# A change to a kernel

A Trainium2 kernel in Tile for eight cores. Each change is traced through the code before it is run; then its result is given, and at the end why.

## The reference

~~~python
import numpy as np
import jax
import jax.numpy as jnp
def _softmax(x, axis=-1):
    return jax.nn.softmax(x, axis=axis)
def _gelu(x):
    return jax.nn.gelu(x, approximate=True)
def _silu(x):
    return jax.nn.silu(x)
def _sigmoid(x):
    return jax.nn.sigmoid(x)
def _layernorm(x, axis=-1, eps=1e-05):
    m = jnp.mean(x, axis=axis, keepdims=True)
    v = jnp.var(x, axis=axis, keepdims=True)
    return (x - m) / jnp.sqrt(v + eps)
def _scatter_add(tgt, idx, src, axis=0):
    return tgt.at[idx].add(src)
def _segment_sum(src, seg, n):
    return jax.ops.segment_sum(src, seg, n)
kernel_name = 'mk_seq_postln_d1_jaxref_r4_0c6e3d'
def setup_float32(seed: int=0):
    np.random.seed(seed)
    _w = jnp.asarray
    def _L0_attn_setup():
        import jax, jax.numpy as jnp
        import numpy as np
        import math
        DIM = 256
        HEADS = 16
        HEAD_DIM = DIM // HEADS
        B, N = (1, 1024)
        key = jax.random.key(0)
        k1, k2, k3, k4 = jax.random.split(key, 4)
        content = jax.random.normal(k1, (B, N, DIM), dtype=jnp.float32)
        Wq = jnp.eye(DIM, dtype=jnp.float32) + 0.02 * jax.random.normal(k2, (DIM, DIM), dtype=jnp.float32)
        Wk = jnp.eye(DIM, dtype=jnp.float32) + 0.02 * jax.random.normal(k3, (DIM, DIM), dtype=jnp.float32)
        Wv = jnp.eye(DIM, dtype=jnp.float32) + 0.02 * jax.random.normal(k4, (DIM, DIM), dtype=jnp.float32)
        return {'content': content, 'Wq': Wq, 'Wk': Wk, 'Wv': Wv}
    _L0_attn_in = _L0_attn_setup()
    def _L0_ffn_setup():
        import jax, jax.numpy as jnp
        import numpy as np
        import math
        DMODEL = 256
        DFF = 1024
        NUM_EXPERTS = 8
        TOPK = 2
        CAP_FACTOR = 1.25
        EPS = 1.1920929e-07
        def _trunc_normal(key, shape, fan_in, scale=1.0):
            std = scale * (1.0 / fan_in) ** 0.5
            return jax.random.truncated_normal(key, -2.0, 2.0, shape, jnp.float32) * std
        key = jax.random.key(0)
        ks = jax.random.split(key, 5)
        return {'x': jax.random.normal(ks[0], (2, 512, DMODEL), jnp.float32), 'router_weight': _trunc_normal(ks[1], (NUM_EXPERTS, DMODEL), DMODEL), 'ff_pre_act_weight': _trunc_normal(ks[2], (NUM_EXPERTS, DFF, DMODEL), DMODEL), 'gate_weight': _trunc_normal(ks[3], (NUM_EXPERTS, DFF, DMODEL), DMODEL), 'ff_post_act_weight': _trunc_normal(ks[4], (NUM_EXPERTS, DMODEL, DFF), DFF)}
    _L0_ffn_in = _L0_ffn_setup()
    _d = {'L0_attn_content': _L0_attn_in['content'], 'L0_attn_Wq': _L0_attn_in['Wq'], 'L0_attn_Wk': _L0_attn_in['Wk'], 'L0_attn_Wv': _L0_attn_in['Wv'], 'L0_ffn_router_weight': _L0_ffn_in['router_weight'], 'L0_ffn_ff_pre_act_weight': _L0_ffn_in['ff_pre_act_weight'], 'L0_ffn_gate_weight': _L0_ffn_in['gate_weight'], 'L0_ffn_ff_post_act_weight': _L0_ffn_in['ff_post_act_weight']}
    _x0 = _d['L0_attn_content']
    _d['L0_attn_content'] = jax.random.normal(jax.random.fold_in(jax.random.key(0), 1), (2, 2048, 256), dtype=_x0.dtype)
    del _x0
    return _d
def reference_float32(L0_attn_content, L0_attn_Wq, L0_attn_Wk, L0_attn_Wv, L0_ffn_router_weight, L0_ffn_ff_pre_act_weight, L0_ffn_gate_weight, L0_ffn_ff_post_act_weight):
    def _L0_attn_ref(content, Wq, Wk, Wv):
        import jax, jax.numpy as jnp
        import numpy as np
        import math
        DIM = 256
        HEADS = 16
        HEAD_DIM = DIM // HEADS
        B, N = (1, 1024)
        b, n, d = content.shape
        Q = (content @ Wq).reshape(b, n, HEADS, HEAD_DIM)
        K = (content @ Wk).reshape(b, n, HEADS, HEAD_DIM)
        V = (content @ Wv).reshape(b, n, HEADS, HEAD_DIM)
        scores = jnp.einsum('bqhd,bkhd->bhqk', Q, K) / math.sqrt(HEAD_DIM)
        alpha = jax.nn.softmax(scores, axis=-1)
        causal = jnp.tril(jnp.ones((n, n), dtype=bool))
        alpha = jnp.where(causal, alpha, jnp.zeros((), dtype=alpha.dtype))
        Y = jnp.einsum('bhqk,bkhd->bqhd', alpha, V).reshape(b, n, d)
        return Y
    def _L0_ffn_ref(x, router_weight, ff_pre_act_weight, gate_weight, ff_post_act_weight):
        import jax, jax.numpy as jnp
        import numpy as np
        import math
        DMODEL = 256
        DFF = 1024
        NUM_EXPERTS = 8
        TOPK = 2
        CAP_FACTOR = 1.25
        EPS = 1.1920929e-07
        def _trunc_normal(key, shape, fan_in, scale=1.0):
            std = scale * (1.0 / fan_in) ** 0.5
            return jax.random.truncated_normal(key, -2.0, 2.0, shape, jnp.float32) * std
        orig_shape = x.shape
        h = x.reshape(-1, DMODEL)
        T = h.shape[0]
        logits = jnp.einsum('th,eh->te', h, router_weight)
        probs = jax.nn.softmax(logits.astype(jnp.float32), axis=-1)
        topk_probs, selected = jax.lax.top_k(probs, TOPK)
        topk_probs = topk_probs / jnp.maximum(topk_probs.sum(-1, keepdims=True), EPS)
        flat_tokens = jnp.repeat(jnp.arange(T), TOPK)
        flat_experts = selected.reshape(-1)
        flat_weights = topk_probs.reshape(-1)
        A = T * TOPK
        capacity = max(1, math.ceil(CAP_FACTOR * A / NUM_EXPERTS))
        weight_order = jnp.argsort(-flat_weights, stable=True)
        grouped_order = jnp.argsort(flat_experts[weight_order], stable=True)
        sort_order = weight_order[grouped_order]
        se = flat_experts[sort_order]
        st = flat_tokens[sort_order]
        sw = flat_weights[sort_order]
        counts = jnp.bincount(se, length=NUM_EXPERTS)
        offsets = jnp.cumsum(counts) - counts
        slot = jnp.arange(A) - offsets[se]
        keep = slot < capacity
        sw = jnp.where(keep, sw, 0.0)
        token_wsum = jnp.zeros(T, jnp.float32).at[st].add(sw)
        kept_w = sw / jnp.maximum(token_wsum[st], EPS)
        FC = NUM_EXPERTS * capacity
        dispatch = jnp.where(keep, se * capacity + slot, FC)
        expert_inputs = jnp.zeros((FC + 1, DMODEL), x.dtype).at[dispatch].set(h[st])
        expert_inputs = expert_inputs[:FC].reshape(NUM_EXPERTS, capacity, DMODEL)
        pre = jnp.einsum('ech,edh->ecd', expert_inputs, ff_pre_act_weight)
        gate = jnp.einsum('ech,edh->ecd', expert_inputs, gate_weight)
        expert_out = jnp.einsum('ecd,ehd->ech', pre * jax.nn.silu(gate), ff_post_act_weight)
        eo_flat = jnp.concatenate([expert_out.reshape(FC, DMODEL), jnp.zeros((1, DMODEL), x.dtype)], axis=0)
        updates = eo_flat[dispatch] * kept_w.astype(x.dtype)[:, None]
        out = jnp.zeros((T, DMODEL), x.dtype).at[st].add(updates)
        return out.reshape(orig_shape)
    x = L0_attn_content
    x = _layernorm(x + _L0_attn_ref(x, L0_attn_Wq, L0_attn_Wk, L0_attn_Wv), axis=-1)
    x = _layernorm(x + _L0_ffn_ref(x, L0_ffn_router_weight, L0_ffn_ff_pre_act_weight, L0_ffn_gate_weight, L0_ffn_ff_post_act_weight), axis=-1)
    return x
_drawn_inputs = setup_float32
def setup_float32(seed=0):
    import zlib
    import numpy as np
    out = dict(_drawn_inputs(seed))
    spreads = {}
    factors = {}
    for name, (base, spread) in spreads.items():
        noise = np.random.default_rng([zlib.crc32(name.encode()), seed]).standard_normal(out[name].shape)
        drawn = base * np.exp(spread * noise) if base else spread * noise
        out[name] = jnp.asarray(drawn.astype(out[name].dtype))
    for name, factor in factors.items():
        out[name] = (out[name] * factor).astype(out[name].dtype)
    return out
def setup_inputs():
    return {k: jnp.asarray(v).astype(jnp.bfloat16) for k, v in setup_float32(0).items()}
def reference(**inputs):
    out = reference_float32(**{k: v.astype(jnp.float32) for k, v in inputs.items()})
    return jax.tree.map(lambda v: v.astype(jnp.bfloat16), out)
~~~

## The kernel

This version passes the check below. Parts that the changes do not touch are left out, as marked.

~~~python
import ml_dtypes
import numpy as np
import concourse.bass as bass
import concourse.tile as tile
from concourse import mybir
AF = mybir.ActivationFunctionType
ALU = mybir.AluOpType
AX = mybir.AxisListType
F32 = mybir.dt.float32
BF16 = mybir.dt.bfloat16
I32 = mybir.dt.int32
U32 = mybir.dt.uint32
N = 2048
D = 256
NH = 16
HD = 16
E = 8
DFF = 1024
NQ = 512
CHUNKS = (256, 256)
SLOTS = {256: 104, 128: 64}
W = 104
CF = 216
KCLAMP = 7.0
SHIFT = 65.0
LIM = 140.0
CLAMP = 5.9
REC_MAX = 1e30
CAP = 1280.0
EPS_LN = 1e-5
EPS = 1.1920929e-07
GROUPS = [list(range(8))]
def input_shard_spec():
    e = (("core_a", "core_b", "hbm"), None, None)
    return {
        "L0_attn_content": ("core_a", None, None),
        "L0_ffn_ff_pre_act_weight": e,
        "L0_ffn_gate_weight": e,
        "L0_ffn_ff_post_act_weight": e,
    }
def _consts():
    cb = np.zeros((128, 512 + W), np.float32)
    cb[:, 0:128] = np.eye(128)
    cb[:, 128:256] = np.triu(np.ones((128, 128)), 1)
    cb[:, 256:384] = 1.0
    cb[:, 384:384 + W] = np.arange(1, W + 1)[None]
    cb[:, 384 + W:] = np.kron(np.eye(4), np.ones((32, 32)))
    cf = np.zeros((128, CF), np.float32)
    cf[:, 0:128] = np.eye(128)
    cf[:, 128:136] = np.arange(8)[None]
    for h in range(4):
        cf[32 * h + 16, 136] = 1.0
        for i in range(17):
            cf[32 * h + i, 144 + 17 * (h // 2) + i] = 1.0
        cf[32 * h:32 * h + 32, 178 + h % 2] = 1.0
        cf[32 * h + 16, 180 + h % 2] = -4 * SHIFT
    cf[:, 185:193] = CAP
    cf[:, 184] = CLAMP
    cf[:, 199] = -CLAMP
    for h in range(4):
        a = h % 2
        cf[32 * h:32 * h + 16, 200 + 2 * a] = CLAMP
        cf[32 * h:32 * h + 16, 201 + 2 * a] = -CLAMP
        cf[32 * h + 16, 200 + 2 * a:202 + 2 * a] = -4 * SHIFT
        cf[32 * h + 16, 184] = 1e9
        cf[32 * h + 16, 199] = 1.0
    cf[:, 204] = CLAMP
    cf[:, 205:208] = KCLAMP
    cf[:, 208] = -KCLAMP
    for h in range(4):
        cf[32 * h + 16, 208] = 1.0
    k = np.arange(128)[:, None]
    i = np.arange(32)[None]
    mk = np.stack([(k <= 4 * i + c) for c in range(4)]).astype(np.float32)
    b = ml_dtypes.bfloat16
    cq = np.zeros((8, 128, 8), np.float32)
    for c in range(8):
        for t in range(4):
            cq[c, :, t] = 4 * (128 * t + np.arange(128)) + c % 4
            cq[c, :, 4 + t] = cq[c, :, t] + 2048 * (c // 4)
    return cb.astype(b), cf, mk.astype(b), cq
def kernel(tc, ins, outs):
    nc = tc.nc
    out = outs[0]
    content = ins["L0_attn_content"]
    cbn, cfn, mkn, cqn = _consts()
    cb_d = nc.inline_tensor(cbn, name="const_b")
    cf_d = nc.inline_tensor(cfn, name="const_f")
    mk_d = nc.inline_tensor(mkn, name="const_m")
    cq_d = nc.inline_tensor(cqn, name="const_q")
    from contextlib import ExitStack
    with ExitStack() as st:
        cst = st.enter_context(tc.sbuf_pool(name="cst", bufs=1))
        sb = st.enter_context(tc.sbuf_pool(name="sb", bufs=1))
        early_st = ExitStack()
        early = early_st.enter_context(tc.sbuf_pool(name="early", bufs=1))
        pY = st.enter_context(tc.psum_pool(name="pY", bufs=1))
        pM = st.enter_context(tc.psum_pool(name="pM", bufs=3))
        mp_st = ExitStack()
        ps_st = ExitStack()
        pS = ps_st.enter_context(tc.psum_pool(name="pS", bufs=2))
        def psum(name):
            return pM.tile([128, 512], F32, name=name, tag="m")
        def psum_b(name):
            return pM.tile([128, 1024], BF16, name=name, tag="m")
        ET = mybir.EngineType
        man0 = tc.manual_schedule(engines={ET.PE, ET.Activation, ET.DVE, ET.Pool, ET.SP})
        man0.__enter__()
        cb = cst.tile([128, 512 + W], BF16, name="cb")
        cf = cst.tile([128, CF], F32, name="cf")
        mk = cst.tile([128, 32], BF16, name="mk")
        xn = early.tile([128, 16, D], BF16, name="xn")
        xq = sb.tile([128, 4, D], BF16, name="xq")
        wn = {k: cst.tile([128, 2, D], BF16, name="wn" + k) for k in "qkv"}
        def load_x(eng, a):
            eng.dma_start(out=xn[:, 4 * a:4 * a + 4, :],
                          in_=content[0, 512 * a:512 * a + 512, :].rearrange("(t p) d -> p t d", p=128))
        def load_wn(eng, k):
            eng.dma_start(out=wn[k][:], in_=ins["L0_attn_W" + k].rearrange("(t p) d -> p t d", p=128))
        load_x(nc.sync, 0)
        pid = nc.sync.partition_id()
        xq_src = content[0].rearrange("(t p c) d -> c p t d", c=4, p=128)
        nc.sync.dma_start(out=xq[:], in_=xq_src[bass.ds(pid % 4, 1)].rearrange("o p t d -> (o p) t d"))
        nc.scalar.dma_start(out=cb[:], in_=cb_d[:])
        load_wn(nc.scalar, "k")
        load_wn(nc.scalar, "q")
        load_x(nc.sync, 1)
        load_wn(nc.scalar, "v")
        nc.sync.dma_start(out=mk[:], in_=mk_d[bass.ds(pid % 4, 1)].rearrange("o p i -> (o p) i"))
        nc.gpsimd.dma_start(out=cf[:], in_=cf_d[:])
        load_x(nc.sync, 2)
        load_x(nc.sync, 3)
        rw = cst.tile([8, D], BF16, name="rw")
        nc.gpsimd.dma_start(out=rw[:], in_=ins["L0_ffn_router_weight"][:, :])
        idb = cb[:, 0:128]
        utri = cb[:, 128:256]
        ones = cb[:, 256:384]
        iota1 = cb[:, 384:384 + W]
        idf = cf[:, 0:128]
        iota8 = cf[:, 128:136]
        kbias = cf[:, 136:137]
        limit = cf[0:1, 185:199]
        blk = cb[:, 384 + W:512 + W]
        sel2 = cf[:, 178:180]
        NSS = 3
        ss = cst.tile([128, NSS, 2], F32, name="ss")
        kmx = cst.tile([128, 4, 4], F32, name="kmx")
        kq = cst.tile([128, 4], F32, name="kq")
        qmx = cst.tile([128, 8], F32, name="qmx")
        prod = cst.tile([128, NSS], BF16, name="prod")
        recs = cst.tile([128, 64], F32, name="recs")
        wp = {k: cst.tile([128, 2, 4, 4, 32], BF16, name="wp" + k) for k in "kq"}
        for k in "kq":
            nc.vector.memset(wp[k][:], 0.0)
        warm = cst.tile([128, 1], F32, name="warm")
        nc.vector.memset(warm[:], 0.0)
        nc.scalar.activation(warm[:], warm[:], AF.Exp)
        def pad_w(k):
            nc.vector.tensor_copy(wp[k][:, :, :, :, 0:HD], wn[k][:].rearrange("p t (g h e) -> p t g h e", g=4, h=4))
        vaug = sb.tile([128, 16, NH, HD + 1], BF16, name="vaug")
        nc.gpsimd.memset(vaug[:, :, :, HD:HD + 1], 1.0)
        v0 = cst.tile([128, 32], BF16, name="v0")
        nc.gpsimd.memset(v0[:], 0.0)
        nc.gpsimd.memset(v0[:, HD:HD + 1], 1.0)
        zz = cst.tile([128, 512], BF16, name="zz")
        nc.vector.memset(zz[:], 0.0)
        xT = early.tile([128, 2, N], BF16, name="xT")
        xqT = early.tile([128, 2, NQ], BF16, name="xqT")
        def xpose(src, dst, t0, nt=4):
            ps = psum_b("xt_ps")
            pv = ps[:, 0:256 * nt].rearrange("p (k t c) -> p k t c", k=2, t=nt)
            for t in range(nt):
                for k in range(2):
                    nc.tensor.transpose(pv[:, k, t, :], src[:, t0 + t, 128 * k:128 * k + 128], idb)
            nc.vector.tensor_copy(dst[:, :, 128 * t0:128 * t0 + 128 * nt],
                                  ps[:, 0:256 * nt].rearrange("p (k n) -> p k n", k=2))
        KT = [sb.tile([128, N], BF16, name=f"KT{g}") for g in range(4)]
        QT = [[sb.tile([128, NQ], BF16, name=f"QT{a}{g}") for g in range(4)] for a in range(2)]
        def absmax(o, i):
            nc.vector.tensor_reduce(out=o, in_=i, op=ALU.max, axis=AX.X, apply_absolute_value=True)
        def bound2(col):
            ps = psum("b_ps")
            nc.tensor.matmul(ps[:, 0:1], lhsT=blk, rhs=prod[:, col:col + 1], start=True, stop=True)
            nc.vector.scalar_tensor_tensor(out=ss[:, col, :], in0=ps[:, 0:1].broadcast_to([128, 2]), scalar=4 * LIM / KCLAMP, in1=sel2,
                                           op0=ALU.is_le, op1=ALU.mult)
        def proj_q(g, c0=0, n=NQ):
            ps = psum("q_ps")
            for k in range(2):
                nc.tensor.matmul(ps[:, 0:n], lhsT=wp["q"][:, k, g].rearrange("p h e -> p (h e)"), rhs=xqT[:, k, c0:c0 + n],
                                 start=(k == 0), stop=(k == 1))
            if g == 0:
                for a in range(2):
                    nc.vector.tensor_scalar(out=QT[a][g][:, c0:c0 + n], in0=ps[:, 0:n], scalar1=cf[:, 200 + 2 * a:201 + 2 * a],
                                            scalar2=cf[:, 201 + 2 * a:202 + 2 * a], op0=ALU.min, op1=ALU.max)
                return
            qs = sb.tile([128, NQ], BF16, name="qs", tag="qs")
            nc.vector.tensor_copy(qs[:], ps[:])
            absmax(prod[:, g - 1:g], qs[:])
            return qs
        def fin_q(g, qs):
            for a in range(2):
                nc.gpsimd.tensor_scalar(out=QT[a][g][:], in0=qs[:], scalar1=ss[:, g - 1, a:a + 1],
                                        scalar2=cf[:, 180 + a:181 + a], op0=ALU.mult, op1=ALU.add)
        def proj_k(g, a):
            ps = psum("k_ps")
            sl = slice(512 * a, 512 * a + 512)
            for k in range(2):
                nc.tensor.matmul(ps[:], lhsT=wp["k"][:, k, g].rearrange("p h e -> p (h e)"), rhs=xT[:, k, sl],
                                 start=(k == 0), stop=(k == 1))
            if g == 0:
                nc.vector.tensor_scalar(out=KT[g][:, sl], in0=ps[:], scalar1=CLAMP, scalar2=cf[:, 199:200],
                                        op0=ALU.min, op1=ALU.max)
            else:
                nc.vector.tensor_scalar(out=KT[g][:, sl], in0=ps[:], scalar1=KCLAMP, scalar2=cf[:, 208:209],
                                        op0=ALU.min, op1=ALU.max)
            bg.done.add(("k", g, a))
        def clamped():
            for a in range(2):
                absmax(qmx[:, a:a + 1], QT[a][0][:])
                yield -1
            for g in range(4):
                for a in range(4):
                    absmax(kmx[:, g, a:a + 1], KT[g][:, 512 * a:512 * a + 512])
                    yield -1
            nc.vector.tensor_reduce(out=kq[:], in_=kmx[:], op=ALU.max, axis=AX.X)
            nc.vector.tensor_reduce(out=qmx[:, 2:3], in_=qmx[:, 0:2], op=ALU.max, axis=AX.X)
            nc.vector.tensor_tensor(out=kq[:], in0=kq[:], in1=cf[:, 204:208], op=ALU.is_ge)
            nc.vector.tensor_reduce(out=kmx[:, 0, 0:1], in_=kq[:], op=ALU.max, axis=AX.X)
            yield -1
        def proj_v(kp):
            ps = psum("v_ps")
            for t in range(2):
                kt = 2 * kp + t
                for k in range(2):
                    nc.tensor.matmul(ps[:, D * t:D * t + D], lhsT=xT[:, k, 128 * kt:128 * kt + 128],
                                     rhs=wn["v"][:, k, :], start=(k == 0), stop=(k == 1))
            nc.vector.tensor_copy(vaug[:, 2 * kp:2 * kp + 2, :, 0:HD],
                                  ps[:].rearrange("p (t h e) -> p t h e", t=2, h=NH))
        mine = early.tile([128, 6144], BF16, name="mine")
        every = sb.tile([128, 8, 6144], BF16, name="every")
        def load_w():
            tl = []
            for nm in ("ff_pre_act", "gate"):
                t = early.tile([128, 8, D], BF16, name="wl" + nm)
                nc.sync.dma_start(out=t[:], in_=ins[f"L0_ffn_{nm}_weight"][0].rearrange("(t p) d -> p t d", p=128))
                tl.append(t)
            t = early.tile([128, 2, DFF], BF16, name="wpost")
            nc.sync.dma_start(out=t[:], in_=ins["L0_ffn_ff_post_act_weight"][0].rearrange("(t p) d -> p t d", p=128))
            tl.append(t)
            return tl
        def weight_steps(pre, gate, post):
            for m, t in enumerate((pre, gate)):
                for k in range(2):
                    ps = psum_b("w_ps")
                    for a in range(8):
                        nc.tensor.transpose(ps[:, 128 * a:128 * a + 128], t[:, a, 128 * k:128 * k + 128], idb)
                    nc.vector.tensor_copy(mine[:, 2048 * m + 1024 * k:2048 * m + 1024 * k + 1024], ps[:])
                    yield 1024
            for a2 in range(2):
                ps = psum_b("w_ps")
                pv = ps[:].rearrange("p (a k c) -> p a k c", a=4, k=2)
                for a in range(4):
                    for k in range(2):
                        nc.tensor.transpose(pv[:, a, k, :], post[:, k, 128 * (4 * a2 + a):128 * (4 * a2 + a) + 128], idb)
                nc.vector.tensor_copy(mine[:, 4096 + 1024 * a2:4096 + 1024 * a2 + 1024], ps[:])
                yield 1024
            with tc.collective(replica_groups=GROUPS, shared_outs=[every[:]], sems=1) as cc:
                (recv,) = cc.sems
                inc = cc.remote_dma_broadcast_einops(every[:], mine[:], remote_sem=recv, repeat="R p f -> S p R f")
                cc.wait_inc(recv, inc, acquire=[every[:]])
            yield 1
        w_pre = every[:, :, 0:2048].rearrange("p e (k f) -> p e k f", k=2)
        w_gate = every[:, :, 2048:4096].rearrange("p e (k f) -> p e k f", k=2)
        w_post = every[:, :, 4096:6144].rearrange("p e (k f) -> p e k f", k=8)
        rwf = cst.tile([8, D], F32, name="rwf")
        rwT = cst.tile([128, 2, 8], BF16, name="rwT")
        def router_w():
            ps = psum("rw_ps")
            for k in range(2):
                nc.tensor.transpose(ps[:, 8 * k:8 * k + 8], rwf[:, 128 * k:128 * k + 128], idf[0:8, 0:8])
            nc.vector.tensor_copy(rwT[:].rearrange("p k e -> p (k e)"), ps[:, 0:16])
        class Background:
            def __init__(self):
                self.gens = []
                self.idle = 0
                self.credit = 0
                self.light = False
                self.hook = 0
                self.later = []
                self.done = set()
            def step(self):
                while self.gens:
                    try:
                        return next(self.gens[0])
                    except StopIteration:
                        self.gens.pop(0)
                return None
            def ensure(self, key):
                while key not in self.done:
                    assert self.step() is not None, key
            def run(self, budget):
                self.hook += 1
                if budget:
                    due = [f for h, f in self.later if h <= self.hook]
                    self.later = [(h, f) for h, f in self.later if h > self.hook]
                    for f in due:
                        budget -= f() or 0
                if self.idle:
                    self.idle -= 1
                    return
                if not budget and not self.light:
                    return
                self.credit = min(self.credit + budget, budget + 300)
                if self.light:
                    self.credit = max(self.credit, 1)
                while self.credit > 0:
                    c = self.step()
                    if c is None:
                        self.credit = 0
# ... lines 320 to 326 left out
            def flush_later(self):
                for _, f in self.later:
                    f()
                self.later = []
        bg = Background()
        NCHK = len(CHUNKS)
        C0 = [sum(CHUNKS[:j]) for j in range(NCHK)]
        Z = [sb.tile([128, CHUNKS[j] // 128, D], F32, name=f"z{j}") for j in range(NCHK)]
        cur = {}
        y_acc = pY.tile([128, 2, 256], F32, name="y")
        nc.vector.memset(y_acc[:], 0.0)
        def emit_qk(j, g, u, a):
            ch = CHUNKS[j]
            s_ = pS.tile([128, 2, 2, ch], F32, name="s", tag="s")
            for b in range(2):
                kt = 2 * u + b
                for i in range(2):
                    r = 64 * i
                    nc.tensor.matmul(s_[:, i, b, :], lhsT=KT[g][r:r + 64, 128 * kt:128 * kt + 128],
                                     rhs=QT[a][g][r:r + 64, C0[j]:C0[j] + ch], start=True, stop=True,
                                     skip_group_check=True)
            return s_
        def emit_exp(j, s_):
            p = sb.tile([128, 2, 2, CHUNKS[j]], BF16, name="p", tag="p", bufs=5)
            nc.scalar.activation(p[:], s_[:], AF.Exp, scale=0.25)
            return p
        def emit_mask(j, u, p):
            pms = {}
            for b in range(2):
                lo = 32 * (2 * u + b) - C0[j]
                if 0 <= lo < CHUNKS[j]:
                    pm = sb.tile([128, 2, 32], BF16, name="pm", tag="pm", bufs=8)
                    nc.vector.tensor_tensor(out=pm[:], in0=p[:, :, b, lo:lo + 32],
                                            in1=mk[:].unsqueeze(1).broadcast_to([128, 2, 32]), op=ALU.mult)
                    pms[b] = pm
            return pms
        def emit_pv(j, g, u, a, p, first):
# ... lines 364 to 373 left out
            for b in range(2):
                for i in range(2):
                    r = 32 * (2 * i + b)
                    if nden[b] < ch:
                        nc.tensor.matmul(y[r:r + HD + 1, a, nden[b]:ch], lhsT=vaug[:, 2 * u + b, 4 * g + a + 2 * i, :],
                                         rhs=p[:, i, b, nden[b]:ch], start=first and not nden[b], stop=False,
                                         tile_position=(0, r), skip_group_check=True)
        def emit_mixed(j, g, u, a, pms):
            y = y_acc
            for b in pms:
                lo = 32 * (2 * u + b) - C0[j]
                for i in range(2):
                    r = 32 * (2 * i + b)
                    nc.tensor.matmul(y[r:r + HD, a, lo:lo + 32], lhsT=vaug[:, 2 * u + b, 4 * g + a + 2 * i, 0:HD],
                                     rhs=pms[b][:, i, :], start=False, stop=False, tile_position=(0, r),
                                     skip_group_check=True)
        def emit_quad_end(j, g):
            ch, nt = CHUNKS[j], CHUNKS[j] // 128
            y = y_acc
            ys = sb.tile([128, 2, ch], F32, name="ys", tag="ys", bufs=1)
            nc.vector.tensor_copy(ys[:], y[:, :, 0:ch])
            def rest():
# ... lines 396 to 400 left out
                yt = sb.tile([128, nt, 4, HD + 1], F32, name="yt", tag="yt", bufs=2)
                pair = ptv.rearrange("p t a (i b e) -> p t a i b e", i=2, b=2)
                even = sb.tile([128, nt, 4, HD + 1], F32, name="yte", tag="yte", bufs=2)
                ytv = yt[:].rearrange("p t (i a) e -> p t i a e", i=2)
                evv = even[:].rearrange("p t (i a) e -> p t i a e", i=2)
                for a in range(2):
                    nc.vector.tensor_scalar(out=evv[:, :, :, a, :], in0=pair[:, :, a, :, 0, 0:HD + 1], scalar1=1e-36,
                                            scalar2=None, op0=ALU.add)
                for a in range(2):
                    nc.vector.tensor_tensor(out=ytv[:, :, :, a, :], in0=pair[:, :, a, :, 1, 0:HD + 1], in1=evv[:, :, :, a, :],
                                            op=ALU.add)
                rec = recs[:, 32 * j + 8 * g:32 * j + 8 * g + 8].rearrange("p (t h o) -> p t h o", t=nt, o=1)
                nc.vector.reciprocal(rec, yt[:, :, :, HD:HD + 1])
                zs = Z[j][:, :, 64 * g:64 * g + 64]
                nc.vector.tensor_tensor(out=zs.rearrange("p t (h e) -> p t h e", h=4), in0=yt[:, :, :, 0:HD],
                                        in1=rec.broadcast_to([128, nt, 4, HD]), op=ALU.mult)
                t0 = C0[j] // 128
                nc.vector.tensor_tensor(out=zs, in0=zs, in1=xq[:, t0:t0 + nt, 64 * g:64 * g + 64], op=ALU.add)
                return 1000
            return rest
        def layernorm(z, nt, outs_, j, tail=False):
            mv = mp.tile([128, nt, 2], F32, name="mv", tag=f"mv{j}", bufs=2)
            stt = mp.tile([128, nt, 6], F32, name="stt", tag=f"stt{j}", bufs=2)
# ... lines 424 to 428 left out
            v = mp.tile([128, nt], F32, name="lnv", tag=f"lnv{j}", bufs=2)
            nc.vector.tensor_scalar(out=v[:], in0=mv[:, :, 1], scalar1=EPS_LN, scalar2=None, op0=ALU.add)
            sh = mp.tile([128, nt], I32, name="lnsh", tag=f"lnsh{j}", bufs=2)
            nc.vector.tensor_scalar(out=sh[:], in0=v[:].bitcast(I32), scalar1=1, scalar2=None, op0=ALU.logical_shift_right)
            y = mp.tile([128, nt], F32, name="lny", tag=f"lny{j}", bufs=2)
            nc.vector.tensor_scalar(out=y[:].bitcast(I32), in0=sh[:], scalar1=-1.0, scalar2=float(0x5F1FFFF9),
                                    op0=ALU.mult, op1=ALU.add)
            for it, (c1, c2) in enumerate(((-0.703952253, 1.68191391), (-0.5, 1.5))):
                a = mp.tile([128, nt], F32, name="lna", tag=f"lna{j}", bufs=2)
                nc.vector.tensor_tensor(out=a[:], in0=y[:], in1=y[:], op=ALU.mult)
                b = mp.tile([128, nt], F32, name="lnb", tag=f"lnb{j}", bufs=2)
                nc.vector.scalar_tensor_tensor(out=b[:], in0=a[:], scalar=c1, in1=v[:], op0=ALU.mult, op1=ALU.mult)
                y2 = mp.tile([128, nt], F32, name="lny", tag=f"lny{j}", bufs=2)
# ... lines 442 to 445 left out
            if tail:
                nb = mp.tile([128, nt], F32, name="lnn", tag=f"lnn{j}", bufs=2)
# ... lines 448 to 457 left out
        def flag_send():
            pay = mp.tile([128, 14], BF16, name="pay")
            nc.vector.memset(pay[:, 13:14], 0.0)
            cnt = mp.tile([128, 2, 8], F32, name="cnt")
            top = mp.tile([128, 4], F32, name="top")
# ... lines 463 to 473 left out
            pall = mp.tile([128, 8, 14], BF16, name="pall")
# ... lines 475 to 478 left out
        def flag_calc():
            ps = psum("f_ps")
            nc.tensor.matmul(ps[0:1, 0:112], lhsT=ones[:, 0:1], rhs=state["pall"][:].rearrange("p r f -> p (r f)"),
                             start=True, stop=True)
            tot = mp.tile([1, 14], F32, name="tot")
            nc.vector.tensor_reduce(out=tot[:], in_=ps[0:1, 0:112].rearrange("p (r f) -> p f r", r=8), op=ALU.add, axis=AX.X)
            nc.vector.tensor_tensor(out=tot[:], in0=tot[:], in1=limit, op=ALU.is_gt)
            fl = mp.tile([1, 1], I32, name="fl")
            nc.vector.tensor_reduce(out=fl[:], in_=tot[:], op=ALU.max, axis=AX.X)
            state["flag"] = fl
            return 100
        state = {}
        FFN = 1
        def moe(j, A):
# ... lines 493 to 495 left out
            def bank(name):
                return tailp["p"].tile([128, 512], F32, name=name, tag="t") if "p" in tailp and name in ("g_ps", "p_ps", "gp_ps") else psum(name)
            def bank_b(name):
                return psum_b(name)
            def evac(o, i, act=True):
                if "p" in tailp and act:
                    nc.scalar.copy(o, i)
                else:
                    nc.vector.tensor_copy(o, i)
            def T(shape, dt, name, bufs=1):
                tag = {"z2": "x1T", "GW": "G", "x1l": "ob"}.get(name, name)
                shared = tag in ("GWT", "eo", "h", "th", "u", "ob", "x1T")
                return mp.tile(shape, dt, name=f"{name}_{j}", tag=f"{tag}{ch if shared else 'j%d' % j}", bufs=bufs)
# ... lines 509 to 585 left out
            G = T([128, nt, 8, Wc], BF16, "G")
# ... lines 587 to 594 left out
            wgen = weights()
            next(wgen)
            if A == 2:
                yield -1
# ... lines 599 to 605 left out
            XE = T([128, 2, 8, Wc], BF16, "XE")
# ... lines 607 to 615 left out
            GWT = T([Wc, nt, 8, 128], BF16, "GWT")
            GW = T([128, nt, 8, Wc], BF16, "GW")
            def gw_build(t, e0):
                for e in range(e0, e0 + 4):
                    nc.gpsimd.tensor_scalar(out=GW[:, t, e, :], in0=iota1[:, 0:Wc], scalar1=pos[:, t, e:e + 1],
                                            scalar2=wt[:, t, e:e + 1], op0=ALU.is_equal, op1=ALU.mult)
            def gw_t(t):
                ps = bank_b("gw_ps")
                for e in range(8):
                    nc.tensor.transpose(ps[0:Wc, 128 * e:128 * e + 128], GW[:, t, e, :], idb)
                evac(GWT[:, t].rearrange("p e c -> p (e c)"), ps[0:Wc, :])
                return 1024
            side = []
            for t in range(nt):
                for e0 in (0, 4):
                    side.append(lambda t=t, e0=e0: gw_build(t, e0))
                    if A == 2:
                        side += [lambda: 1] * 3
            if A > 2:
                side += [lambda: 1] * 4
            for t in range(nt):
                side.append(lambda t=t: gw_t(t))
            if A > 2:
                side += [flag_send] + [lambda: 1] * 5 + [flag_calc]
            eo = T([Wc, 8, D], BF16, "eo")
            hs = {}
# ... lines 642 to 657 left out
            def post(e, hf):
                if hf == 0:
                    hs["op"] = bank("eo_ps")
                op, h = hs["op"], hs[e]
                for a in range(4 * hf, 4 * hf + 4):
                    nc.tensor.matmul(op[0:Wc, 0:D], lhsT=h[:, a, :], rhs=w_post[:, e, a, :], start=(a == 0), stop=(a == 7))
                if hf:
                    hs["n"] = e + 1
                    evac(eo[:, e, :], op[0:Wc, 0:D])
            cp = y_acc if A > 2 else None
            cdone = [0]
            def combine(upto):
                for e in range(cdone[0], upto):
                    for t in range(nt):
                        nc.tensor.matmul(cp[:, t, :], lhsT=GWT[:, t, e, :], rhs=eo[:, e, :], start=(e == 0 and t == 0),
                                         stop=(e == 7), skip_group_check=True)
                cdone[0] = upto
            yield FFN
            for e in range(8):
                for a0 in range(0, 8, A):
# ... lines 678 to 688 left out
                    if pend:
                        finish_round(*pend.pop(0))
                    pend.append((e, a0, gp, pp))
                    yield 4 * A * Wc
                    if side and not (e == 0 and a0 == 0):
# ... lines 694 to 721 left out
            rc = mp.tile([128, nt, 8, D], BF16, name=f"rc{j}", tag=f"rc{ch}", bufs=1)
            store(j, ob, rc, nt)
            yield 1
        def slow():
            def ptail(name):
                return tailp["p"].tile([128, 512], F32, name=name, tag="t")
            def run(gen):
                for _ in gen:
                    pass
            T = lambda shape, dt, name, bufs=1: mp.tile(shape, dt, name="s_" + name, bufs=bufs)
# ... lines 732 to 742 left out
            for a in range(4):
                xb = ap.tile([128, 4, D], BF16, name="xb")
                nc.sync.dma_start(out=xb[:], in_=content[0, 512 * a:512 * a + 512, :].rearrange("(t p) d -> p t d", p=128))
                xtb = ap.tile([128, 2, 512], BF16, name="xtb")
                xpose(xb, xtb, 0)
                for g in range(4):
                    ps = psum("sl_k")
                    for k in range(2):
                        nc.tensor.matmul(ps[:], lhsT=wp["k"][:, k, g].rearrange("p h e -> p (h e)"), rhs=xtb[:, k, :],
                                         start=(k == 0), stop=(k == 1))
                    nc.vector.tensor_copy(KT[g][:, 512 * a:512 * a + 512], ps[:])
            xtb = ap.tile([128, 2, 512], BF16, name="xtb")
            xpose(x0, xtb, 0)
            for g in range(4):
                ps = psum("sl_q")
                for k in range(2):
                    nc.tensor.matmul(ps[:], lhsT=wp["q"][:, k, g].rearrange("p h e -> p (h e)"), rhs=xtb[:, k, :],
                                     start=(k == 0), stop=(k == 1))
                for a in range(2):
                    nc.vector.tensor_scalar(out=QT[a][g][:], in0=ps[:], scalar1=cf[:, 178 + a:179 + a], scalar2=None, op0=ALU.mult)
            cm = ap.tile([128, N], BF16, name="cm")
            for t in range(4):
# ... lines 765 to 768 left out
                for h in range(NH):
# ... lines 770 to 780 left out
                    p = ap.tile([128, N], BF16, name="p", bufs=2)
# ... lines 782 to 789 left out
                    pt = ap.tile([128, 16, 128], BF16, name="pt", bufs=2)
# ... lines 791 to 797 left out
                    for k in range(16):
                        nc.tensor.matmul(yp[:, 0:HD], lhsT=pt[:, k, :], rhs=vaug[:, k, h, 0:HD], start=(k == 0), stop=(k == 15))
                    nc.vector.tensor_scalar(out=zt[:, HD * h:HD * h + HD], in0=yp[:, 0:HD], scalar1=dn[:, 0:1], scalar2=None,
                                            op0=ALU.mult)
                nc.vector.tensor_tensor(out=zt, in0=zt, in1=x0[:, t, :], op=ALU.add)
# ... lines 803 to 860 left out
            wd = nc.dram_tensor("weights_by_expert", [8, 8, NQ], F32)
# ... lines 862 to 866 left out
            with tc.sbuf_pool(name="slow_rank", bufs=1) as rp:
                for hf in range(2):
                    for t in range(4):
                        before = rp.tile([128, 4, 512], BF16, name="before")
# ... lines 871 to 873 left out
                        for e in range(8):
                            wb = rp.tile([128, 4, 512], F32, name="wb", bufs=2)
                            nc.sync.dma_start(out=wb[:], in_=wd[e, 4 * hf:4 * hf + 4, :].partition_broadcast(128))
                            tie = rp.tile([128, 4, 512], BF16, name="tie")
# ... lines 878 to 880 left out
                                                           op0=ALU.is_gt, op1=ALU.add)
                            nc.vector.tensor_reduce(out=rank[:, hf, t, e:e + 1], in_=tie[:].rearrange("p r i -> p (r i)"),
                                                    op=ALU.add, axis=AX.X)
            kw = T([128, 4, 8], F32, "kw")
            nc.vector.tensor_tensor(out=kw[:], in0=rank[:, 0], in1=rank[:, 1], op=ALU.add)
            nc.vector.scalar_tensor_tensor(out=kw[:], in0=kw[:], scalar=CAP, in1=wt[:], op0=ALU.is_lt, op1=ALU.mult)
            ws = T([128, 4, 1], F32, "ws")
            nc.vector.tensor_reduce(out=ws[:], in_=kw[:], op=ALU.add, axis=AX.X)
            nc.vector.tensor_scalar(out=ws[:], in0=ws[:], scalar1=EPS, scalar2=None, op0=ALU.max)
            nc.vector.reciprocal(ws[:], ws[:])
            nc.vector.tensor_tensor(out=kw[:], in0=kw[:], in1=ws[:].broadcast_to([128, 4, 8]), op=ALU.mult)
            with tc.sbuf_pool(name="slow_ffn", bufs=1) as fp:
                for e in range(8):
                    h = fp.tile([128, 8, 512], BF16, name="h", bufs=2)
                    for a in range(8):
                        gp, pp = ptail("sl_g"), ptail("sl_p")
                        for dst, w_ in ((gp, w_gate), (pp, w_pre)):
                            for k in range(2):
                                nc.tensor.matmul(dst[:], lhsT=w_[:, e, k, 128 * a:128 * a + 128],
                                                 rhs=xt2[:, k].rearrange("p t c -> p (t c)"), start=(k == 0), stop=(k == 1))
                        th = fp.tile([128, 512], BF16, name="th", bufs=2)
                        nc.scalar.activation(th[:], gp[:], AF.Silu)
                        nc.vector.tensor_tensor(out=h[:, a, :], in0=th[:], in1=pp[:], op=ALU.mult)
                    for t in range(4):
                        op = psum("sl_o")
                        for a in range(8):
                            nc.tensor.matmul(op[:, 0:D], lhsT=h[:, a, 128 * t:128 * t + 128], rhs=w_post[:, e, a, :],
                                             start=(a == 0), stop=(a == 7))
                        zt = Z[t // 2][:, t % 2, :]
                        nc.vector.scalar_tensor_tensor(out=zt, in0=op[:, 0:D], scalar=kw[:, t, e:e + 1], in1=zt,
                                                       op0=ALU.mult, op1=ALU.add)
            with tc.sbuf_pool(name="slow_out", bufs=1) as op_:
                for j in range(2):
                    ob = op_.tile([128, 2, D], BF16, name="ob", bufs=2)
                    run(layernorm(Z[j], 2, [ob], j))
                    rc = op_.tile([128, 2, 8, D], BF16, name="rc", bufs=2)
                    store(j, ob, rc, 2)
        def store(j, ob, rc, nt):
            with tc.collective(replica_groups=GROUPS, shared_outs=[rc[:]], sems=nt) as cc:
                for t in range(nt):
                    inc = cc.remote_dma_broadcast_einops(rc[:, t], ob[:, t], remote_sem=cc.sems[t], repeat="R p f -> S p R f")
                for t in range(nt):
                    cc.wait_inc(cc.sems[t], inc, acquire=[rc[:, t]])
            for t in range(nt):
                for b in range(2):
                    dst = out[b].rearrange("(t p c) d -> t p c d", p=128, c=4)[C0[j] // 128 + t]
                    nc.sync.dma_start(out=dst, in_=rc[:, t, 4 * b:4 * b + 4, :])
        def startup():
            wps = psum("warm_ps")
            for _ in range(6):
                nc.tensor.matmul(wps[:], lhsT=zz[:, 0:128], rhs=zz[:], start=True, stop=True)
            pad_w("k")
            xpose(xn, xT, 0)
            pad_w("q")
            xpose(xq, xqT, 0, 2)
            proj_k(0, 0)
            bg.done.add(("k", 0, 0))
            proj_q(0, 0, 256)
            xpose(xn, xT, 4)
        def prologue():
            for what in "k1 v0 v1 x2 v2 k2 x3 v3 k3".split():
                i = int(what[1])
                if what[0] == "x":
                    xpose(xn, xT, 4 * i)
                elif what[0] == "v":
                    proj_v(i)
                    bg.done.add(("v", i))
                else:
                    proj_k(0, i)
                    bg.done.add(("k", 0, i))
                yield 1024
            nc.vector.tensor_copy(rwf[:], rw[:])
            xpose(xq, xqT, 2, 2)
            yield 512
            wts = load_w()
            wst = weight_steps(*wts)
            for g in range(1, 4):
                qs = proj_q(g)
                yield 1024
                for a in range(4):
                    proj_k(g, a)
                    yield 1024
                    if a == 1:
                        bound2(g - 1)
                        fin_q(g, qs)
                        bg.done.add(("q", g))
                        yield 1
                if g == 1:
                    for _ in range(4):
                        yield next(wst)
                elif g == 2:
                    yield from wst
            proj_q(0, 256, 256)
            yield 512
            for i in range(4, 8):
                proj_v(i)
                bg.done.add(("v", i))
                yield 1024
            router_w()
            yield 64
        def open_mp():
            nonlocal mp
            if mp is None:
                while bg.step() is not None:
                    pass
                early_st.close()
                mp = mp_st.enter_context(tc.sbuf_pool(name="mp", bufs=1, reuse_waits="tile"))
        startup()
        man0.__exit__(None, None, None)
        man = tc.manual_schedule(engines={ET.PE, ET.Activation, ET.DVE})
        man.__enter__()
        mp = None
        bg.gens.append(prologue())
        units = []
        for j in range(NCHK):
            diag = sorted({(32 * 0 + C0[j] + 32 * i) // 64 for i in range(CHUNKS[j] // 32)})
            order = diag + [u for u in range(8) if u not in diag]
            for g in range(4):
                for ui, u in enumerate(order):
                    for a in range(2):
                        units.append((j, g, u, a, ui == 0 and a == 0, ui == 7 and a == 1))
        ptile, masks = {}, {}
        L = len(units)
        def do_pv(ms):
            ms = [m for m in ms if 0 <= m < L]
            for m in ms:
                j, g, u, a, first, last = units[m]
                masks[m] = emit_mask(j, u, ptile[m])
            for m in ms:
                j, g, u, a, first, last = units[m]
                if j == 0 and g == 0 and u < 4:
                    bg.ensure(("v", u))
                if first:
                    do_mixed(keep=ms[ms.index(m):], only=m)
                    quad_end()
                emit_pv(j, g, u, a, ptile[m], first)
                cur["last"] = (j, g, last, m)
            do_mixed(keep=ms)
            if not masks:
                quad_end()
        def do_mixed(keep=(), only=L):
            for m in sorted(masks):
                if m < only and (m not in keep or not masks[m]):
                    j, g, u, a, first, last = units[m]
                    emit_mixed(j, g, u, a, masks.pop(m))
        def quad_end():
            if "last" not in cur or not cur["last"][2]:
                return
            j, g, last, m = cur.pop("last")
            rest = emit_quad_end(j, g)
            if m == L - 1:
                rest()
                return
            bg.later.append((bg.hook + 2, rest))
            if g == 3:
                def start_moe():
                    open_mp()
                    bg.gens.append(moe(j, 2))
                    cl = clamped()
                    for i in range(19):
                        bg.later.append((bg.hook + 8 + 2 * i, lambda: next(cl) + 1))
                bg.later.append((bg.hook + 3, start_moe))
        for n in range(L + 2):
            s_ = None
            if n < L:
                ahead = units[min(n + 2, L - 1)]
                if ahead[0] == 0 and n:
                    bg.ensure(("k", ahead[1], ahead[2] // 2))
                    if ahead[1]:
                        bg.ensure(("q", ahead[1]))
                j, g, u, a, first, last = units[n]
                s_ = emit_qk(j, g, u, a)
            if n % 2:
                do_pv((n - 3, n - 2))
            if n < 16:
                bg.run(1100)
            elif n < 64:
                bg.run(720)
            elif n < L:
                bg.run(1500 * (1 - n % 2))
            if n < L:
                ptile[n] = emit_exp(j, s_)
        do_mixed()
        quad_end()
        bg.flush_later()
        ps_st.close()
        tailp["p"] = st.enter_context(tc.psum_pool(name="pT", bufs=4, reuse_waits="tile"))
        last = moe(NCHK - 1, 4)
        for quota in (0, 0, 5, 2, 1, 1, 1) + (2,) * 99:
            c = next(last)
            if c == FFN:
                break
            while quota > 0 and state.get(NCHK - 2) != "combined":
                c = bg.step()
                if c is None:
                    break
                quota -= 1
        while state.get(NCHK - 2) != "combined":
            bg.step()
        for c in last:
            bg.step()
        man.__exit__(None, None, None)
        rv = nc.values_load(state["flag"][0:1, 0:1], min_val=0, max_val=1)
        mp_st.close()
        with tc.If(rv > 0):
            with tc.sbuf_pool(name="slow", bufs=1) as mp:
                slow()
~~~

## The check

Each version is built for the chip and then run in the instruction-level simulator with its race detector on. The run must end, and the outputs must be finite and agree with the reference within bounds. A version can fail by a data race, a semaphore race, a deadlock, NaN or inf, wrong values, a read of memory that it has not written, or a refusal by the build. The simulator fills memory that was never written with NaN and refuses most reads of bytes that still belong to an earlier tile. Tile gives a tile its slot at its first write; tiles of one tag take their slots in the order in which the code first writes them, while other ready work may be reordered; a deadlock over slots is found when the kernel is built.

## Change 1, to the kernel above

~~~diff
--- before.py
+++ after.py
@@ -156,7 +156,7 @@
         nc.vector.memset(warm[:], 0.0)
         nc.scalar.activation(warm[:], warm[:], AF.Exp)
         def pad_w(k):
-            nc.vector.tensor_copy(wp[k][:, :, :, :, 0:HD], wn[k][:].rearrange("p t (g h e) -> p t g h e", g=4, h=4))
+            nc.vector.tensor_scalar(out=wp[k][:, :, :, :, 0:HD], in0=wn[k][:].rearrange("p t (g h e) -> p t g h e", g=4, h=4), scalar1={"q": 32.0, "k": 32.0}[k], scalar2=None, op0=ALU.mult)
         vaug = sb.tile([128, 16, NH, HD + 1], BF16, name="vaug")
         nc.gpsimd.memset(vaug[:, :, :, HD:HD + 1], 1.0)
         v0 = cst.tile([128, 32], BF16, name="v0")
~~~

### Trace

1. The diff has one hunk. Inside `pad_w(k)`, `nc.vector.tensor_copy(wp[k]...)` becomes `nc.vector.tensor_scalar(... scalar1={"q": 32.0, "k": 32.0}[k], scalar2=None, op0=ALU.mult)`. Output `wp[k][:, :, :, :, 0:HD]`, input `wn[k]`, engine, shapes and tiles stay. No semaphore, tag or PSUM bank is named.

2. Is the new instruction legal? Output and input are both [128, 2, 4, 4, 16] BF16 in SBUF. The output steps are t 512, g 128, h 32, e 1, so t, g and h fold into one dimension of 32 steps. The immediate is fp32 and there is one input tensor. The Trainium skill's VectorE page lists `tensor_scalar` beside `tensor_copy` in the same modes. The dictionary has keys "q" and "k", exactly the two calls in `startup`. Legal.

3. Are its bytes ordered? `load_wn(nc.scalar, "k")` and `"q"` write `wn`. `nc.vector.memset(wp[k][:], 0.0)` writes all of `wp`, and columns 16..31 of each head stay zero. Reader, writer and engine are as for the copy, and Tile derives the dependencies from these accesses. No race is added.

4. Who consumes the factor? `proj_k` and `proj_q` use `wp` as stationary operand, so K and Q each leave PSUM 32 times larger, and their dot product 1024 times larger. Is 1/1024 applied later? `emit_exp` still reads `AF.Exp, scale=0.25`, which is 1/sqrt(16) alone. `CLAMP`, `KCLAMP`, `LIM` and `sel2` are unchanged. V uses `wn["v"]` directly and is not scaled. Nothing printed on the fast path divides the factor out.

5. Group 0 by numbers. The weights are near the identity and the content is standard normal, so a typical K element was about 1 and is now about 32. `proj_k(0, a)` clips to ±5.9 and `proj_q(0, ...)` clips likewise, so nearly every element becomes a sign times 5.9. Can the exponent overflow? The largest dot is 16 × 5.9² ≈ 557; row 16 adds -260, giving 297 × 0.25 ≈ 74. exp(74) ≈ 1.4e32, and 2048 of them make about 3e35, finite in fp32 and BF16.

6. Groups 1 to 3. `absmax(prod[:, g - 1:g], qs[:])` now gives about 100 per row, so the sum through `blk` over 16 live rows is about 1600. The bound is `4 * LIM / KCLAMP` = 80, so `is_le` gives 0 and `ss` is zero. `fin_q` then writes 0 plus the bias, -260 in row 16. Row 16 of K is max(min(0, 7), 1) = 1, so every score is -260 and every p is exp(-65) ≈ 6e-29. Is the denominator zero? 2048 × 6e-29 ≈ 1.2e-25, above the 1e-36 added, and its reciprocal is about 8e24. Finite, but these heads become a uniform average.

7. Does the fallback repair this? `clamped` compares the K maxima with `cf[:, 204:208]`, 5.9 for group 0 and 7 for the rest. The clipped K reaches those limits, so the indicator becomes 1. How `flag_send` packs it is left out, but `limit` is 0 beyond its eight capacity entries, so a nonzero entry there would make `flag_calc` raise the flag and `tc.If(rv > 0)` run `slow()`.

8. `slow()` rebuilds KT and QT with `lhsT=wp["k"]` and `wp["q"]`, the same scaled tiles. K goes through a plain copy and Q is multiplied by `cf[:, 178 + a]`, which is 0 or 1. So its scores carry 1024 as well. Its softmax lines are left out; in the version before the change they served unscaled weights, so they cannot remove a factor that did not exist then.

9. How large is the error there? A true row has self score about 4 against 2048 keys of spread about 1, a diffuse softmax with weight near 0.02 on itself. With 1024 the row is nearly one-hot. Might the layernorm hide that, since picking itself gives about 2x? The self dot is about 16 ± 6, while the best other key reaches about 14, so many heads pick another key, and later keys are masked to zero. Heads then mix 2x, x and x plus a foreign v, an order-one change that layernorm keeps.

10. Weighing: build, ordering and memory close. The fast path gives clipped and uniform attention, and the slow path gives one-hot attention; both are finite on the printed lines. An inf inside the unseen softmax of `slow()` is a lesser possibility. The forecast is finite values far from the reference, on every schedule.

Verdict before the run: it gives wrong values (chance of passing: 3 in 100).

### Result

The version gave wrong values.

~~~text
AssertionError: relative error 3.711590e-01 > 2e-2
assert 0.37115900969163707 < 0.02
~~~

## Trying a fix

Step 4 found it: relative error 0.371 against 2e-2 follows from the factor 1024 in Q·K that nothing removes. `xpose` can supply 1/32 for both projections, also in `slow()`, leaving clamps and bounds valid; `proj_v`, which shares `xT`, must then supply 32.

~~~diff
--- before.py
+++ after.py
@@ -173,6 +173,7 @@
                 for k in range(2):
                     nc.tensor.transpose(pv[:, k, t, :], src[:, t0 + t, 128 * k:128 * k + 128], idb)
-            nc.vector.tensor_copy(dst[:, :, 128 * t0:128 * t0 + 128 * nt],
-                                  ps[:, 0:256 * nt].rearrange("p (k n) -> p k n", k=2))
+            nc.vector.tensor_scalar(out=dst[:, :, 128 * t0:128 * t0 + 128 * nt],
+                                    in0=ps[:, 0:256 * nt].rearrange("p (k n) -> p k n", k=2),
+                                    scalar1=1.0 / 32.0, scalar2=None, op0=ALU.mult)
         KT = [sb.tile([128, N], BF16, name=f"KT{g}") for g in range(4)]
         QT = [[sb.tile([128, NQ], BF16, name=f"QT{a}{g}") for g in range(4)] for a in range(2)]
@@ -235,6 +236,7 @@
                     nc.tensor.matmul(ps[:, D * t:D * t + D], lhsT=xT[:, k, 128 * kt:128 * kt + 128],
                                      rhs=wn["v"][:, k, :], start=(k == 0), stop=(k == 1))
-            nc.vector.tensor_copy(vaug[:, 2 * kp:2 * kp + 2, :, 0:HD],
-                                  ps[:].rearrange("p (t h e) -> p t h e", t=2, h=NH))
+            nc.vector.tensor_scalar(out=vaug[:, 2 * kp:2 * kp + 2, :, 0:HD],
+                                    in0=ps[:].rearrange("p (t h e) -> p t h e", t=2, h=NH),
+                                    scalar1=32.0, scalar2=None, op0=ALU.mult)
         mine = early.tile([128, 6144], BF16, name="mine")
         every = sb.tile([128, 8, 6144], BF16, name="every")
~~~

Powers of two only shift exponents, so K, Q and V return to their former values before clamping or rounding, and the weights stay scaled. Tiles, engines, dependencies and space stay the same. The risk is a left-out caller of `xpose`; all printed callers feed these projections, and `xt2` has four dimensions, which the slice in `xpose` does not fit. The unchanged access patterns make a build refusal unlikely. Chance of passing: 94 in 100.

The patched version passed the check.

The run confirms that 1/32 on the transposed content and 32 on V bring the outputs within the bound; it does not show that `slow()` ran, tests neither hunk alone, and was not made on a chip. The patch cures the fault and keeps the scaled weights. That no left-out line calls `xpose` or reads its output unscaled is an assumption resting on the printed callers.

## Why change 1 failed

The deciding rule comes from the code: a factor put into both score operands must be divided out before the exponential, and before any clamp or bound whose constant assumes the old size. Before the change the plain copy in `pad_w` kept the weights at their own size, which `CLAMP`, `KCLAMP`, `LIM` and `scale=0.25` fit. The new instruction is legal, so a chip would compute the same wrong attention (not run there).

The trace in hindsight. The cause was reached; step 4 decided it, with step 8 showing that the fallback reads the same scaled tiles. Recounted: 4 × 140 / 7 = 80; 16 × 5.9² ≈ 557; (557 − 260) × 0.25 ≈ 74; 2048 × exp(−65) ≈ 1.2e-25; all hold. "Nearly every element" in step 5 is loose: with a spread of about 32, roughly one element in seven stays inside ±5.9. The failing result settles the doubt in step 10: the error is a finite number, not an inf. Steps 7 and 8 rested on left-out lines of `flag_send` and of the softmax in `slow()`, and step 9 was an estimate. Which path produced the failing output remains open, though step 7's reading that the flag rises is likely. The patched version passes with the scaled weights kept, which bears out step 4: the missing inverse was the fault, not the multiplication itself.

To carry over. When a change scales an operand of a score product, look for the inverse factor before the exponential, and check every clamp, threshold and fallback that reads the same scaled tile.
